# A change to a kernel

A Trainium2 kernel in Tile for eight cores. Each change is traced through the code before it is run; then its result is given, and at the end why.

## The inputs

From the reference program:

~~~python
kernel_name = 'mk_prb_d1_jaxref_r8_7e4c6c'
~~~

The reference program's inputs, by name, type and shape, before any split over the cores:

~~~text
L0_attn_hidden_states: bfloat16 [4, 1024, 128]
L0_attn_Wq: bfloat16 [1024, 128]
L0_attn_Wk: bfloat16 [1024, 128]
L0_attn_Wv: bfloat16 [1024, 128]
L0_attn_Wa: bfloat16 [16, 128]
L0_attn_ba: bfloat16 [16]
L0_attn_Wb: bfloat16 [16, 128]
L0_attn_bb: bfloat16 [16]
L0_attn_conv_q_w: bfloat16 [1024, 1, 4]
L0_attn_conv_q_b: bfloat16 [1024]
L0_attn_conv_k_w: bfloat16 [1024, 1, 4]
L0_attn_conv_k_b: bfloat16 [1024]
L0_attn_conv_v_w: bfloat16 [1024, 1, 4]
L0_attn_conv_v_b: bfloat16 [1024]
L0_attn_Wg: bfloat16 [1024, 128]
L0_attn_bg: bfloat16 [1024]
L0_attn_Wo: bfloat16 [128, 1024]
L0_ffn_gate_w: bfloat16 [128, 8]
L0_ffn_gate_b: bfloat16 [8]
L0_ffn_w1: bfloat16 [8, 128, 512]
L0_ffn_b1: bfloat16 [8, 512]
L0_ffn_w2: bfloat16 [8, 512, 128]
L0_ffn_b2: bfloat16 [8, 128]
~~~

## The kernel

This version passes the check below.

~~~python
from concourse import mybir
import concourse.bass as bass
from concourse.kernels.custom_comms.mesh import tile_mesh_allgather_device
F32 = mybir.dt.float32
BF = mybir.dt.bfloat16
ALU = mybir.AluOpType
ACTF = mybir.ActivationFunctionType
AX = mybir.AxisListType
GROUP = [list(range(8))]
NEG = -30000.0
def input_shard_spec():
    b = ("core_a", "core_b")
    spec = {"L0_attn_hidden_states": (b, None, None), "L0_attn_Wo": (None, "hbm")}
    for n in ("Wq", "Wk", "Wv", "Wa", "Wb", "Wg"):
        spec["L0_attn_" + n] = ("hbm", None)
    for n in ("conv_q_w", "conv_k_w", "conv_v_w"):
        spec["L0_attn_" + n] = ("hbm", None, None)
    for n in ("conv_q_b", "conv_k_b", "conv_v_b", "bg", "ba", "bb"):
        spec["L0_attn_" + n] = ("hbm",)
    spec["L0_ffn_w1"] = ("hbm", None, None)
    spec["L0_ffn_w2"] = ("hbm", None, None)
    spec["L0_ffn_b1"] = ("hbm", None)
    spec["L0_ffn_b2"] = ("hbm", None)
    return spec
def bc(ap, shape):
    return ap.to_broadcast(shape)
def kernel(tc, ins, outs):
    nc = tc.nc
    A = {k[8:]: v for k, v in ins.items() if k.startswith("L0_attn_")}
    M = {k[7:]: v for k, v in ins.items() if k.startswith("L0_ffn_")}
    out = outs[0]
    NT = 8
    pid = nc.vector.partition_id()
    import contextlib
    st = contextlib.ExitStack()
    with st:
        P = lambda name, bufs=1: st.enter_context(tc.sbuf_pool(name=name, bufs=bufs))
        cst = P("cst")
        per = P("per")
        wk = P("wk", 2)
        w1p = P("w1p", 1)
        dr = st.enter_context(tc.tile_pool(name="dr", bufs=1, space=bass.MemoryType.DRAM))
        ps = st.enter_context(tc.psum_pool(name="ps", bufs=1))
        NB = {"n": 3, "s": 3, "g": 2}
        def psum(shape, dt=F32, tag="g"):
            return ps.tile(shape, dt, name="ps_" + tag, tag=tag, bufs=NB[tag])
        V, S, G, T = nc.vector, nc.scalar, nc.gpsimd, nc.tensor
        x = per.tile([128, NT, 128], BF, name="x")
        nc.sync.dma_start(out=x[:], in_=A["hidden_states"][0].rearrange("(n p) d -> p n d", p=128))
        wrawt = per.tile([128, 4, 4, 128], BF, name="wrawt", tag="wraw")
        wraw = {}
        cw = {}
        for n in ("k", "v", "q"):
            cw[n] = per.tile([128, 4, 4], BF, name="cw" + n)
            (nc.scalar if n == "k" else nc.gpsimd).dma_start(out=cw[n][:], in_=A[f"conv_{n}_w"].rearrange("(t p) o k -> p t (o k)", p=128))
        for n in ("k", "v", "q", "g"):
            wraw[n] = wrawt[:, "kvqg".index(n)]
            eng = nc.sync if n in "vg" else nc.scalar
            eng.dma_start(out=wraw[n], in_=A["W" + n].rearrange("(t p) d -> p t d", p=128))
        ones = cst.tile([128, 512], BF, name="ones")
        V.memset(ones[:], 1.0)
        ident = cst.tile([128, 128], BF, name="ident")
        G.affine_select(ident[:], ones[:, 0:128], pattern=[[-1, 128]], compare_op=ALU.is_equal, fill=0.0, base=0, channel_multiplier=1)
        wab = per.tile([16, 128], BF, name="wab")
        nc.sync.dma_start(out=wab[0:8, :], in_=A["Wa"][:, :])
        nc.sync.dma_start(out=wab[8:16, :], in_=A["Wb"][:, :])
        bab = per.tile([1, 16], BF, name="bab")
        nc.sync.dma_start(out=bab[:, 0:8], in_=A["ba"][None, :])
        nc.sync.dma_start(out=bab[:, 8:16], in_=A["bb"][None, :])
        brow = per.tile([128, 2, 512], BF, name="brow")
        G.memset(brow[:], 0.0)
        nc.scalar.dma_start(out=brow[0:1, 0, :], in_=A["conv_k_b"][None, :])
        nc.scalar.dma_start(out=brow[0:1, 1, :], in_=A["conv_v_b"][None, :])
        gw = per.tile([128, 8], BF, name="gw")
        nc.sync.dma_start(out=gw[:], in_=M["gate_w"][:, :])
        gb = per.tile([1, 8], BF, name="gb")
        nc.sync.dma_start(out=gb[:], in_=M["gate_b"][None, :])
        wo = per.tile([128, 4, 128], BF, name="wo")
        nc.sync.dma_start(out=wo[:], in_=A["Wo"].rearrange("d (t c) -> d t c", c=128))
        bcol_b = per.tile([128, 2, 4], BF, name="bcol_b")
        nc.gpsimd.dma_start(out=bcol_b[:, 0, :], in_=A["conv_q_b"].rearrange("(t p) -> p t", p=128))
        nc.gpsimd.dma_start(out=bcol_b[:, 1, :], in_=A["bg"].rearrange("(t p) -> p t", p=128))
        mb1b = per.tile([128, 4, 4], BF, name="mb1b")
        nc.gpsimd.dma_start(out=mb1b[:], in_=M["b1"].rearrange("e (f p) -> p e f", p=128))
        mb2 = per.tile([4, 128], BF, name="mb2")
        nc.sync.dma_start(out=mb2[:], in_=M["b2"][:, :])
        mw = per.tile([128, 2, 2048], BF, name="mw", tag="mw")
        mw1 = mw[:, 0].rearrange("p (e f) -> p e f", e=4)
        mw2 = mw[:, 1].rearrange("p (e f d) -> p e f d", e=4, f=4)
        nc.sync.dma_start(out=mw1, in_=M["w1"].rearrange("e d f -> d e f"))
        nc.sync.dma_start(out=mw2, in_=M["w2"].rearrange("e (f p) d -> p e f d", p=128))
        blk = cst.tile([128, 128], BF, name="blk")
        G.memset(blk[:], 0.0)
        G.memset(blk[0:64, 0:64], 1.0)
        G.memset(blk[64:128, 64:128], 1.0)
        tri = cst.tile([128, 128], BF, name="tri")
        G.affine_select(tri[:], blk[:], pattern=[[1, 128]], compare_op=ALU.is_ge, fill=0.0, base=0, channel_multiplier=-1)
        strl = cst.tile([128, 128], BF, name="strl")
        G.affine_select(strl[:], blk[:], pattern=[[-1, 128]], compare_op=ALU.is_gt, fill=0.0, base=0, channel_multiplier=1)
        negm = cst.tile([128, 512], BF, name="negm")
        for i in range(4):
            G.tensor_scalar(negm[:, i * 128:(i + 1) * 128], tri[:], -NEG, NEG, ALU.mult, ALU.add)
        act = {"cls": None, "prev": [], "cur": []}
        def tab(cls, bi):
            if act["cls"] != cls:
                act["prev"], act["cur"], act["cls"] = act["cur"], [], cls
            for p in act["prev"]:
                tc.add_manual_dep(bi.ins, p.ins.name, mybir.DependencyInfo(mybir.DependencyClass.NoSync, mybir.DependencyReason.DATA), reason="act table phase")
            act["cur"].append(bi)
            return bi
        gates = {}
        def gate(key, bi):
            if key in gates:
                tc.add_manual_dep(bi.ins, gates[key].ins.name, mybir.DependencyInfo(mybir.DependencyClass.NoSync, mybir.DependencyReason.DATA), reason="order on one engine")
            return bi
        def rsqrt(dst, src, shape, nm):
            y = wk.tile(shape, F32, name="rs_y" + nm, bufs=1)
            t = wk.tile(shape, F32, name="rs_t" + nm, bufs=1)
            V.tensor_scalar(y[:].bitcast(mybir.dt.int32), src.bitcast(mybir.dt.int32), -0.5, 1597463007.0, ALU.mult, ALU.add)
            for it in range(3):
                V.tensor_tensor(t[:], y[:], y[:], ALU.mult)
                V.tensor_tensor(t[:], t[:], src, ALU.mult)
                V.tensor_scalar(t[:], t[:], -0.5, 1.5, ALU.mult, ALU.add)
                V.tensor_tensor(dst if it == 2 else y[:], y[:], t[:], ALU.mult)
        stats = wk.tile([128, NT, 6], F32, name="stats")
        mv = per.tile([128, NT, 2], F32, name="mv")
        for n in range(NT):
            V.bn_stats(stats[:, n, :], x[:, n, :])
            V.bn_aggr(mv[:, n, :], stats[:, n, :])
        rstd = per.tile([128, NT], F32, name="rstd")
        vpe = wk.tile([128, NT], F32, name="vpe")
        V.tensor_scalar(vpe[:], mv[:, :, 1], 1e-5, None, ALU.add)
        rsqrt(rstd[:], vpe[:], [128, NT], "l")
        xn = per.tile([128, NT, 128], BF, name="xn", tag="xn")
        xnT = per.tile([128, 3 + 1024], BF, name="xnT")
        V.memset(xnT[:, 0:3], 0.0)
        xT = per.tile([128, 1024], BF, name="xT", tag="xn")
        for hf in range(2):
            pt = psum([128, 4, 128], BF, "s")
            for n4 in range(4):
                n = hf * 4 + n4
                V.tensor_scalar(xn[:, n, :], x[:, n, :], mv[:, n, 0:1], rstd[:, n:n + 1], ALU.subtract, ALU.mult)
                T.transpose(pt[:, n4, :], xn[:, n, :], ident[:])
            V.tensor_copy(xnT[:, 3 + hf * 512:3 + hf * 512 + 512], pt[:].rearrange("p a b -> p (a b)"))
        wabT = per.tile([128, 16], BF, name="wabT")
        pt = psum([128, 16], BF, "g")
        T.transpose(pt[:], wab[:], ident[0:16, 0:16])
        V.tensor_copy(wabT[:], pt[:])
        pz = psum([128, NT, 16], F32, "g")
        for n in range(NT):
            T.matmul(pz[:, n, :], lhsT=xnT[:, 3 + n * 128:3 + (n + 1) * 128], rhs=wabT[:], start=(n == 0), stop=False, skip_group_check=True)
            T.matmul(pz[:, n, :], lhsT=ones[0:1, 0:128], rhs=bab[:], start=False, stop=True, skip_group_check=True)
        sp = per.tile([128, NT, 16], F32, name="sp")
        z = wk.tile([128, NT, 16], F32, name="z")
        V.tensor_scalar(z[:], pz[:], -1.0, None, ALU.mult)
        az = wk.tile([128, NT, 16], F32, name="az")
        S.activation(az[:], z[:], ACTF.Abs)
        tab("e0", S.activation(az[:], az[:], ACTF.Exp, scale=-1.0))
        tab("l0", S.activation(az[:], az[:], ACTF.Ln, bias=1.0))
        V.tensor_scalar(z[:], z[:], 0.0, None, ALU.max)
        V.tensor_tensor(sp[:], z[:], az[:], ALU.add)
        la = per.tile([128, NT, 8], BF, name="la")
        V.tensor_scalar(la[:], sp[:, :, 0:8], -1.0, None, ALU.mult)
        WTt = per.tile([128, 3, 4, 4, 128], BF, name="WTt", tag="wtt")
        WT = {}
        k_ = 0
        for n in ("k", "v", "q"):
            WT[n] = WTt[:, "kvq".index(n)]
            for ct in range(4):
                dg = wk.tile([128, 4, 128], BF, name="dg", tag="GB", bufs=4)
                V.tensor_tensor(dg[:], bc(ident[:, None, :], [128, 4, 128]), bc(cw[n][:, ct, :, None], [128, 4, 128]), ALU.mult)
                pw = psum([128, 4, 128], F32, "n")
                T.matmul(pw[:], lhsT=wraw[n][:, ct, :], rhs=dg[:], start=True, stop=True)
                if n == "v" and ct % 2:
                    V.tensor_copy(WT[n][:, :, ct, :], pw[:])
                else:
                    S.copy(WT[n][:, :, ct, :], pw[:])
                k_ += 1
        bcol = per.tile([128, 2, 4], F32, name="bcol")
        G.tensor_copy(bcol[:], bcol_b[:])
        mb1 = per.tile([128, 4, 4], F32, name="mb1")
        G.tensor_copy(mb1[:], mb1b[:])
        pg = psum([128, 2, 64], F32, "g")
        T.matmul(pg[:, 0, :], lhsT=tri[:], rhs=la[:].rearrange("p n h -> p (n h)"), start=True, stop=True)
        T.matmul(pg[:, 1, :], lhsT=strl[:], rhs=la[:].rearrange("p n h -> p (n h)"), start=True, stop=True)
        gam = per.tile([128, 2, NT, 8], F32, name="gam")
        tab("e1", S.activation(gam[:].rearrange("p a n h -> p a (n h)"), pg[:], ACTF.Exp))
        sqb = per.tile([128, NT, 8], F32, name="sqb")
        tab("e1", S.activation(sqb[:], sp[:, :, 8:16], ACTF.Exp, scale=-0.5))
        Kr = per.tile([128, NT, 512], BF, name="Kr")
        Vr = per.tile([128, NT, 512], BF, name="Vr")
        KQT = per.tile([128, 2, 4, 1024], BF, name="KQT")
        GT = per.tile([128, 4, 1024], BF, name="GT", tag="gt")
        yg = GT
        Krv = Kr[:].rearrange("p n (h d) -> p n h d", h=8)
        Vrv = Vr[:].rearrange("p n (h d) -> p n h d", h=8)
        ss = per.tile([128, NT, 8], F32, name="ss")
        rho = per.tile([128, NT, 8], F32, name="rho")
        xy = per.tile([128, 2, NT, 8], F32, name="xy")
        NH = 4
        Hbs = [per.tile([128, 4, 128], BF, name=f"Hb{i}") for i in range(NH)]
        Tec = per.tile([128, 32, 64], BF, name="Tec")
        TTec = per.tile([128, 32, 64], BF, name="TTec")
        TTe = per.tile([128, 32, 128], BF, name="TTe", tag="tte")
        Xf = [per.tile([128, 8, 128], BF, name=f"Xf{i}") for i in range(2)]
        X2f = [per.tile([128, 8, 128], BF, name=f"X2f{i}") for i in range(2)]
        TT2f = [per.tile([128, 8, 128], BF, name=f"TT2f{i}") for i in range(3)]
        AIT = per.tile([128, 32, 128], BF, name="AIT")
        PTs = [per.tile([128, 32, 128], BF, name="PT0", tag="pt0"), None]
        Es, GBs, tl, W2, cpts = {}, {}, {}, {}, {}
        def first(key, bi, done):
            if not done:
                gate(key, bi)
            return True
        def proj_kv(n, tg="n"):
            d = n < 4
            for j, w in enumerate(("k", "v")):
                pk = psum([128, 512], F32, tg)
                for k in range(4):
                    d = first("pk", T.matmul(pk[:], lhsT=xnT[:, n * 128 + k:n * 128 + k + 128], rhs=WT[w][:, k, :, :], start=(k == 0), stop=False), d)
                T.matmul(pk[:], lhsT=ones[:, 0:128], rhs=brow[:, j, :], start=False, stop=True)
                tab("s0", S.activation((Kr, Vr)[j][:, n, :], pk[:], ACTF.Silu))
                yield
        def proj_q(hf, tg="n"):
            d = hf == 0
            for ct in range(4):
                pq = psum([128, 512], F32, tg)
                for k in range(4):
                    d = first("pk", T.matmul(pq[:], lhsT=WT["q"][:, k, ct, :], rhs=xnT[:, hf * 512 + k:hf * 512 + k + 512], start=(k == 0), stop=(k == 3)), d)
                tab("s0", S.activation(KQT[:, 1, ct, hf * 512:hf * 512 + 512], pq[:], ACTF.Silu, bias=bcol[:, 0, ct:ct + 1]))
                yield
        def proj_g(tg="n"):
            d = False
            for ct in range(4):
                for hf in range(2):
                    pq = psum([128, 512], F32, tg)
                    d = first("pk", T.matmul(pq[:], lhsT=WgT[:, ct, :], rhs=xnT[:, 3 + hf * 512:3 + hf * 512 + 512], start=True, stop=True), d)
                    tab("s0", S.activation(GT[:, ct, hf * 512:hf * 512 + 512], pq[:], ACTF.Silu, bias=bcol[:, 1, ct:ct + 1]))
                    yield
        def ssq(n):
            key = "none" if n < 4 else "t0"
            ksq = wk.tile([128, 512], BF, name="ksq")
            if n < 4:
                S.activation(ksq[:], Kr[:, n], ACTF.Square)
            else:
                G.tensor_tensor(ksq[:], Kr[:, n], Kr[:, n], ALU.mult)
            gate(key, V.tensor_reduce(ss[:, n], ksq[:].rearrange("p (h d) -> p h d", h=8), AX.X, ALU.add))
            V.tensor_scalar(ss[:, n], ss[:, n], 1e-24, None, ALU.max)
            rsqrt(rho[:, n], ss[:, n], [128, 8], "k")
            V.tensor_tensor(rho[:, n], rho[:, n], sqb[:, n], ALU.mult)
            scale(V, Krv[:, n], Krv[:, n], rho[:, n])
            yield
        def scale(eng, dst, src, sc):
            return eng.tensor_tensor(dst, src, bc(sc[:, :, None], [128, 8, 64]), ALU.mult)
        def sumsq(which, n, sq):
            pq = psum([128, 8, 64], F32, "gs"[1 - which])
            for h in range(8):
                T.matmul(pq[:, h, :], lhsT=Es[n][:, h, :], rhs=sq[:, h, :], start=(h == 0), stop=True, skip_group_check=True)
            V.tensor_reduce(xy[:, which, n, :], pq[:], AX.X, ALU.max)
        def prepE(n, cls):
            le = wk.tile([128, 8, 128], BF, name="le", bufs=2)
            gates[f"le{n}"] = (V if n in (1, 3) else G).tensor_tensor(le[:], bc(tri[:, None, :], [128, 8, 128]), bc(la[:, n, :, None], [128, 8, 128]), ALU.mult)
            if n < 6:
                E = wk.tile([128, 8, 128], BF, name="E", bufs=5)
            else:
                E = wtb[:, 32 + (n - 6) * 8:40 + (n - 6) * 8, :]
            Es[n] = E
            for i in range(2):
                pe = psum([128, 512], F32, "g")
                T.matmul(pe[:], lhsT=strl[:], rhs=le[:, i * 4:i * 4 + 4, :], start=True, stop=False)
                T.matmul(pe[:], lhsT=ident[:], rhs=negm[:], start=False, stop=True)
                tab(cls, S.activation(E[:, i * 4:i * 4 + 4, :].rearrange("p a b -> p (a b)"), pe[:], ACTF.Exp))
            yield
            lx = wk.tile([128, 8, 64], BF, name="lx", bufs=1)
            gates[f"lx{n}"] = G.tensor_copy(lx[:], bc(la[:, n, :, None], [128, 8, 64]))
            pb = psum([128, 4, 128], F32, "g")
            for hp in range(4):
                T.matmul(pb[:, hp, :], lhsT=lx[:, 2 * hp:2 * hp + 2, :].rearrange("p r d -> p (r d)"), rhs=tri[:], start=True, stop=True)
            GBs[n] = wk.tile([128, 4, 128], BF, name="GB", tag="GB", bufs=4)
            tab(cls, S.activation(GBs[n][:], pb[:], ACTF.Exp))
            yield
        def prepK(n, tg):
            t0 = n * 128
            g0 = (n % 4) * 8
            E, PT = Es[n], PTs[n // 4]
            pt = psum([128, 4, 128], BF, tg)
            for hp in range(4):
                T.transpose(pt[:, hp, :], Kr[:, n, hp * 128:hp * 128 + 128], ident[:])
            S.copy(KQT[:, 0, :, t0:t0 + 128], pt[:])
            yield
            for j, dst in enumerate((AIT, PT)):
                for par in range(2):
                    rows = slice(par * 64, par * 64 + 64)
                    pm = psum([128, 4, 128], F32, tg)
                    for hp in range(4):
                        gates["pk" if n < 4 else "pk1"] = T.matmul(pm[:, hp, :], lhsT=KQT[rows, 0, hp, t0:t0 + 128], rhs=KQT[rows, j, hp, t0:t0 + 128], start=True, stop=True)
                    V.tensor_tensor(dst[:, g0 + par:g0 + 8:2, :], pm[:], E[:, par:8:2, :], ALU.mult)
                    yield
                if j == 0:
                    if n % 4 == 0:
                        cpts[n // 4] = wk.tile([128, 32, 32], BF, name="cpt", tag="cT", bufs=1)
                    for q in range(4):
                        r = slice(q * 32, q * 32 + 32)
                        V.tensor_copy(cpts[n // 4][r, g0:g0 + 8, :], AIT[r, g0:g0 + 8, q * 32:q * 32 + 32])
                    G.affine_select(AIT[:, g0:g0 + 8, :], AIT[:, g0:g0 + 8, :], pattern=[[0, 8], [-1, 128]], compare_op=ALU.not_equal, fill=1.0, base=0, channel_multiplier=1)
        def prepL(n):
            t0 = n * 128
            ksq = wk.tile([128, 8, 64], BF, name="ksq")
            gate(("t0", "t1")[n // 4], V.tensor_tensor(ksq[:], Krv[:, n], Krv[:, n], ALU.mult))
            sumsq(1, n, ksq)
            yield
            KG = wk.tile([128, 8, 64], BF, name="KG", bufs=4)
            Kt = wk.tile([128, 8, 64], BF, name="Kt", bufs=4)
            tl[n] = (KG, Kt)
            scale(G, KG[:], Krv[:, n], gam[:, 0, n])
            gate(("t0", "t1")[n // 4], scale(V, Vrv[:, n], Vrv[:, n], sqb[:, n]))
            scale(G, Kt[:], Krv[:, n], gam[:, 1, n])
            gate(("t0", "t1")[n // 4], V.tensor_tensor(KQT[:, 0, :, t0:t0 + 128], KQT[:, 1, :, t0:t0 + 128], GBs[n][:], ALU.mult))
            yield
        def t16(b):
            cpt = cpts[b]
            Ad = wk.tile([128, 33, 32], BF, name="Ad", tag="AT", bufs=1)
            V.transpose(Ad[:, 0:32, :], cpt[:].rearrange("p g t -> p t g"))
            yield
            Td = wk.tile([128, 33, 32], BF, name="Td", bufs=1)
            Tf = Td[:].rearrange("p a b -> p (a b)")
            G.memset(Td[:], 0.0)
            G.memset(Tf[:, 0:1024:33], 1.0)
            def diag16(t):
                return t[:].rearrange("p a b -> p (a b)").rearrange("p (b x) -> p b x", b=2)[:, :, 0:512].rearrange("p b (t s) -> p b t s", s=32)
            Tv, Av = diag16(Td), diag16(Ad)
            for r in range(15):
                m, w = 15 - r, r + 1
                tmp = wk.tile([128, 2, 15, 16], BF, name="tmp", bufs=2)
                V.tensor_tensor(tmp[:, :, 0:m, 0:w], bc(Av[:, :, r + 1:16, r:r + 1], [128, 2, m, w]), bc(Tv[:, :, r:r + 1, 0:w], [128, 2, m, w]), ALU.mult)
                V.tensor_tensor(Tv[:, :, r + 1:16, 0:w], Tv[:, :, r + 1:16, 0:w], tmp[:, :, 0:m, 0:w], ALU.subtract)
                if r % 2:
                    yield
            Tc = wk.tile([128, 32, 32], BF, name="Tc", tag="cT", bufs=1)
            TTc = wk.tile([128, 32, 32], BF, name="TTc", tag="AT", bufs=1)
            V.transpose(TTc[:].rearrange("p g t -> p t g"), Td[:, 0:32, :])
            V.transpose(Tc[:].rearrange("p g s -> p s g"), Td[:, 0:32, :].rearrange("p t s -> p s t"))
            for q in range(4):
                r = slice(q * 32, q * 32 + 32)
                cc_ = (q % 2) * 32
                gates[f"t{b}"] = V.tensor_copy(Tec[r, :, cc_:cc_ + 32], Tc[r, :, :])
                (S.copy if q % 2 else G.tensor_copy)(TTe[r, :, q * 32:q * 32 + 32], TTc[r, :, :])
            for q in range(4):
                r = slice(q * 32, q * 32 + 32)
                cc_ = (q % 2) * 32
                (S.copy if q % 2 else G.tensor_copy)(TTec[r, :, cc_:cc_ + 32], TTc[r, :, :])
            yield
        def newton(n):
            g0 = (n % 4) * 8
            Xc = wk.tile([128, 8, 64], BF, name="Xc", bufs=2)
            T1 = wk.tile([128, 8, 64], BF, name="T1c", bufs=2)
            TT1 = wk.tile([128, 8, 64], BF, name="TT1c", bufs=2)
            X, X2, TT2 = Xf[n % 2], X2f[n % 2], TT2f[n % 3]
            def mm(lhs, rhs):
                pp = psum([128, 8, 64], F32, "n")
                for g in range(8):
                    T.matmul(pp[:, g, :], lhsT=lhs[:, g, :], rhs=rhs[:, g, :], start=True, stop=True)
                return pp
            i2 = bc(ident2[:, None, :], [128, 8, 64])
            a, tec, ttec, tte = AIT[:, g0:g0 + 8], Tec[:, g0:g0 + 8], TTec[:, g0:g0 + 8], TTe[:, g0:g0 + 8]
            lo, hi = slice(0, 64), slice(64, 128)
            pp = mm(a, tec)
            V.tensor_tensor(Xc[:], i2, pp[:], ALU.subtract)
            yield
            for q in (lo, hi):
                G.tensor_copy(X[q, :, q], Xc[q])
            pp = mm(tte, Xc)
            S.copy(T1[:], pp[:])
            yield
            pp = mm(a, T1)
            for q in (lo, hi):
                V.tensor_tensor(X2[q, :, q], bc(ident2[q, None, :], [64, 8, 64]), pp[q], ALU.subtract)
            pp = mm(X, ttec)
            S.copy(TT1[:], pp[:])
            yield
            pp = mm(X2, TT1)
            for q in (lo, hi):
                S.copy(TT2[q, :, q], pp[q])
            yield
            pw = psum([128, 4, 128], F32, "n")
            KG = tl[n][0]
            for par in range(2):
                for hp in range(4):
                    T.matmul(pw[par * 64:par * 64 + 64, hp, :], lhsT=KG[:, 2 * hp + par, :], rhs=TT2[:, 2 * hp + par, :], start=(hp == 0), stop=True, skip_group_check=True)
            WKT = wk.tile([128, 4, 128], BF, name="WKT", bufs=4)
            S.activation(WKT[:], pw[:], ACTF.Copy, scale=-1.0)
            W2[n] = (WKT, TT2)
            yield
        def pair(ap):
            return ap.rearrange("p (h r) d -> p h (r d)", r=2)
        def scan(n):
            WKT, TT2 = W2[n]
            Kt, GB, PT = tl[n][1], GBs[n], PTs[n // 4]
            g0 = (n % 4) * 8
            t0 = n * 128
            U = wk.tile([128, 8, 64], BF, name="U", bufs=2)
            pu = psum([128, 8, 64], F32, "s")
            for h in range(8):
                T.matmul(pu[:, h, :], lhsT=TT2[:, h, :], rhs=Vrv[:, n, h, :], start=(h == 0), stop=False, skip_group_check=True)
            po = None
            first = True
            for cp in range(2):
                c = 2 * n + cp
                H0, H1 = Hbs[c % NH], Hbs[(c + 1) % NH]
                rows = slice(cp * 64, cp * 64 + 64)
                if c < 15:
                    dgm = wk.tile([128, 4, 128], BF, name="dgm", bufs=3)
                    gate("lx3", G.tensor_tensor(dgm[:], bc(ident[:, None, :], [128, 4, 128]), bc(GB[:, :, cp * 64 + 63:cp * 64 + 64], [128, 4, 128]), ALU.mult))
                for hp in range(4):
                    T.matmul(pair(pu[rows])[:, hp, :], lhsT=WKT[:, hp, cp * 64:cp * 64 + 64], rhs=H0[:, hp, :], start=False, stop=True, skip_group_check=True)
                V.tensor_copy(U[rows, 0:4, :], pu[rows, 0:4, :])
                S.copy(U[rows, 4:8, :], pu[rows, 4:8, :])
                yield
                if c < 15:
                    ph = psum([128, 4, 128], F32, "s")
                    for hp in range(4):
                        T.matmul(ph[:, hp, :], lhsT=dgm[:, hp, :], rhs=H0[:, hp, :], start=(hp == 0), stop=False, skip_group_check=True)
                    for hp in range(4):
                        T.matmul(ph[:, hp, :], lhsT=pair(Kt[rows])[:, hp], rhs=pair(U[rows])[:, hp], start=False, stop=True, skip_group_check=True)
                    V.tensor_copy(H1[0:64, :, 0:64], ph[0:64, :, 0:64])
                    S.copy(H1[64:128, :, 64:128], ph[64:128, :, 64:128])
                if po is None:
                    po = psum([128, 4, 128], F32, "s")
                for hp in range(4):
                    T.matmul(po[:, hp, cp * 64:cp * 64 + 64], lhsT=H0[:, hp, :], rhs=KQT[:, 0, hp, t0 + cp * 64:t0 + cp * 64 + 64], start=first, stop=False, skip_group_check=True)
                    first = False
                yield
            usq = wk.tile([128, 8, 64], BF, name="usq", bufs=1)
            S.activation(usq[:], pu[:], ACTF.Square)
            for hp in range(4):
                for par in range(2):
                    T.matmul(po[par * 64:par * 64 + 64, hp, :], lhsT=U[:, 2 * hp + par, :], rhs=PT[:, g0 + 2 * hp + par, :], start=False, stop=True, skip_group_check=True)
            V.tensor_tensor(yg[:, :, t0:t0 + 128], po[:], GT[:, :, t0:t0 + 128], ALU.mult)
            sumsq(0, n, usq)
            yield
        def sequential():
            for ct in range(4):
                for hf in range(2):
                    pq = psum([128, 512], F32, "g")
                    T.matmul(pq[:], lhsT=WgT[:, ct, :], rhs=xnT[:, 3 + hf * 512:3 + hf * 512 + 512], start=True, stop=True)
                    S.activation(GT[:, ct, hf * 512:hf * 512 + 512], pq[:], ACTF.Silu, bias=bcol[:, 1, ct:ct + 1])
            qd = dr.tile([1024, 512], BF, name="qd")
            kd = dr.tile([1024, 512], BF, name="kd")
            ad = dr.tile([1024, 8], F32, name="ad")
            aa = wk.tile([128, NT, 8], F32, name="aa", tag="sxy", bufs=1)
            S.activation(aa[:], sp[:, :, 0:8], ACTF.Exp, scale=-1.0)
            nc.sync.dma_start(out=ad[:, :].rearrange("(n p) h -> p n h", p=128), in_=aa[:])
            VT = KQT[:, 0]
            for n in range(NT):
                pt = psum([128, 4, 128], BF, "g")
                for hp in range(4):
                    T.transpose(pt[:, hp, :], KQT[:, 1, hp, n * 128:n * 128 + 128], ident[:])
                qs = wk.tile([128, 512], BF, name="qs", tag="ksq")
                V.tensor_copy(qs[:], pt[:].rearrange("p a b -> p (a b)"))
                nc.sync.dma_start(out=qd[n * 128:n * 128 + 128, :], in_=qs[:])
                nc.sync.dma_start(out=kd[n * 128:n * 128 + 128, :], in_=Kr[:, n, :])
                pt = psum([128, 4, 128], BF, "g")
                for hp in range(4):
                    T.transpose(pt[:, hp, :], Vr[:, n, hp * 128:hp * 128 + 128], ident[:])
                V.tensor_copy(VT[:, :, n * 128:n * 128 + 128], pt[:])
            f1 = wk.tile([128, 2, 4, 64], F32, name="f1", tag="T1", bufs=1)
            st_, w = f1[:, 0], f1[:, 1]
            V.memset(f1[:], 0.0)
            with tc.For_i(0, 1024, 1) as t:
                kq = wk.tile([128, 2, 4, 64], BF, name="kq", tag="ksq")
                ab = wk.tile([128, 4], F32, name="ab", tag="ab", bufs=1)
                uu = wk.tile([128, 3, 4], F32, name="uu", tag="uu", bufs=1)
                for par in range(2):
                    r = slice(par * 64, par * 64 + 64)
                    for j, d in enumerate((kd, qd)):
                        nc.sync.dma_start(out=kq[r, j], in_=bc(d[bass.ds(t, 1), :].rearrange("o (h r d) -> o r h d", r=2, d=64)[:, par], [64, 4, 64]))
                    nc.sync.dma_start(out=ab[r, :], in_=bc(ad[bass.ds(t, 1), :].rearrange("o (h r) -> o r h", r=2)[:, par], [64, 4]))
                V.tensor_tensor(w, st_, kq[:, 0], ALU.mult)
                V.tensor_reduce(uu[:, 0], w, AX.X, ALU.add)
                V.tensor_tensor(uu[:, 0], uu[:, 0], ab[:], ALU.mult)
                V.tensor_tensor(uu[:, 1], VT[:, :, bass.ds(t, 1)].rearrange("p h o -> p (h o)"), uu[:, 0], ALU.subtract)
                V.tensor_tensor(st_, st_, bc(ab[:, :, None], [128, 4, 64]), ALU.mult)
                V.tensor_tensor(w, kq[:, 0], bc(uu[:, 1, :, None], [128, 4, 64]), ALU.mult)
                V.tensor_tensor(st_, st_, w, ALU.add)
                V.tensor_scalar(st_, st_, -5.0, 5.0, ALU.max, ALU.min)
                V.tensor_tensor(w, st_, kq[:, 1], ALU.mult)
                V.tensor_reduce(uu[:, 2], w, AX.X, ALU.add)
                V.tensor_tensor(yg[:, :, bass.ds(t, 1)], uu[:, 2, :, None], GT[:, :, bass.ds(t, 1)], ALU.mult)
        def drive(*gs):
            gs = [g if isinstance(g, tuple) else (g, 1) for g in gs]
            while gs:
                keep_ = []
                for g, k in gs:
                    alive = True
                    for _ in range(k):
                        if next(g, g) is g:
                            alive = False
                            break
                    if alive:
                        keep_.append((g, k))
                gs = keep_
        def chain(*gs):
            for g in gs:
                yield from (g() if callable(g) else g)
        def both(n):
            gs = [newton(n), prepL(n)]
            while gs:
                gs = [g for g in gs if next(g, g) is not g]
                yield
        def call(f, *a):
            f(*a)
            yield
        drive(chain(*[prepE(n, "e1") for n in range(4)]))
        ident2 = cst.tile([128, 64], F32, name="ident2")
        for q in (0, 64):
            G.tensor_scalar(ident2[q:q + 64, :], ident[q:q + 64, q:q + 64], 2.0, None, ALU.mult)
        utri = cst.tile([128, 128], BF, name="utri")
        G.affine_select(utri[:], ones[:, 0:128], pattern=[[1, 128]], compare_op=ALU.is_ge, fill=0.0, base=0, channel_multiplier=-1)
        srow = cst.tile([128, 2, 128], F32, name="srow")
        for i in range(2):
            G.affine_select(srow[:, i, :], ones[:, 0:128], pattern=[[0, 128]], compare_op=ALU.is_equal, fill=0.0, base=-(i * 64 + 63), channel_multiplier=1)
        ctab = cst.tile([128, 8, 10], F32, name="ctab")
        G.memset(ctab[:], 0.0)
        for b in range(1, 4):
            for r in range(0, 2 * b, 2):
                G.memset(ctab[:, 2 * b:2 * b + 2, r:r + 1], 1.0)
        for p in range(8):
            G.memset(ctab[:, p:p + 1, 8 + p % 2:9 + p % 2], 1.0)
        for i in range(NH):
            G.memset(Hbs[i][:], 0.0)
        for tz in [TTe, Tec, TTec] + Xf + X2f + TT2f:
            gate("lx3", G.memset(tz[:].bitcast(F32), 0.0))
        kv = [proj_kv(n) for n in range(4)]
        WgT = per.tile([128, 4, 128], BF, name="WgT")
        WoT = per.tile([128, 4, 128], BF, name="WoT")
        pt = psum([128, 8, 128], BF, "s")
        for ct in range(4):
            T.transpose(pt[:, ct, :], wraw["g"][:, ct, :], ident[:])
            T.transpose(pt[:, 4 + ct, :], wo[:, ct, :], ident[:])
        V.tensor_copy(WgT[:], pt[:, 0:4, :])
        V.tensor_copy(WoT[:], pt[:, 4:8, :])
        csel = cst.tile([128, 10], F32, name="csel")
        V.tensor_copy(csel[:], ctab[:, bass.ds(pid, 1), :].rearrange("p a b -> p (a b)"))
        for hf in range(2):
            pt = psum([128, 4, 128], BF, "s")
            for n4 in range(4):
                T.transpose(pt[:, n4, :], x[:, hf * 4 + n4, :], ident[:])
            gates["xT"] = V.tensor_copy(xT[:, hf * 512:hf * 512 + 512], pt[:].rearrange("p a b -> p (a b)"))
        wl = per.tile([128, NT, 4], F32, name="wl")
        wlT = per.tile([4, NT, 128], BF, name="wlT")
        acc = per.tile([128, NT, 128], F32, name="acc", tag="wraw")
        gate("le3", V.tensor_scalar(acc[:], x[:], 0.5, None, ALU.mult))
        def moe(hf, e, tg="n"):
            hT = wk.tile([128, 4, 512], BF, name="hT", bufs=1)
            for f in range(4):
                pf = psum([128, 512], F32, tg)
                T.matmul(pf[:], lhsT=mw1[:, e, f * 128:(f + 1) * 128], rhs=xnT[:, 3 + hf * 512:3 + hf * 512 + 512], start=True, stop=True)
                S.activation(hT[:, f, :], pf[:], ACTF.Relu, bias=mb1[:, e, f:f + 1])
                if f == 1:
                    yield
            yield
            po = psum([128, 4, 128], F32, tg)
            for t4 in range(4):
                for f in range(4):
                    T.matmul(po[:, t4, :], lhsT=hT[:, f, t4 * 128:(t4 + 1) * 128], rhs=mw2[:, e, f, :], start=(f == 0 and t4 == 0), stop=(f == 3), skip_group_check=True)
            for t4 in range(4):
                n = hf * 4 + t4
                V.scalar_tensor_tensor(acc[:, n, :], po[:, t4, :], wl[:, n, e:e + 1], acc[:, n, :], ALU.mult, ALU.add)
            yield
        def outproj(dst, n0, nn):
            po = psum([128, 4, 128], F32, "g")
            first = True
            for t4 in range(nn):
                n = n0 + t4
                T.matmul(po[:, t4, :], lhsT=wlT[:, n, :], rhs=mb2[:], start=first, stop=False, skip_group_check=True)
                first = False
                for hp in range(4):
                    T.matmul(po[:, t4, :], lhsT=yg[:, hp, n * 128:(n + 1) * 128], rhs=WoT[:, hp, :], start=False, stop=(hp == 3), skip_group_check=True)
            V.tensor_tensor(dst, po[:, 0:nn, :], acc[:, n0:n0 + nn, :], ALU.add)
        def exchange(part, every):
            tile_mesh_allgather_device(tc, every[:], part[:].rearrange("p n d -> p (n d)"), "R p f -> S p R f", replica_groups=GROUP)
        def finish(every, n0, nn):
            ev = every[:].rearrange("p (b h) (n d) -> p b h n d", h=2, d=128)
            for b in range(0, 4, 2):
                V.tensor_tensor(res[:, b:b + 2, n0:n0 + nn], ev[:, b:b + 2, 0], ev[:, b:b + 2, 1], ALU.add)
                for b_ in (b, b + 1):
                    (nc.sync, nc.scalar)[b_ % 2].dma_start(out=out[b_, n0 * 128:(n0 + nn) * 128].rearrange("(n p) d -> p n d", p=128), in_=res[:, b_, n0:n0 + nn])
        def routing():
            plg = psum([128, NT, 8], F32, "s")
            for n in range(NT):
                T.matmul(plg[:, n, :], lhsT=xT[:, n * 128:(n + 1) * 128], rhs=gw[:], start=(n == 0), stop=True, skip_group_check=True)
            pcs = psum([128, 2, 8], F32, "s")
            T.matmul(pcs[:, 0, :], lhsT=ones[:, 0:128], rhs=gw[:], start=True, stop=True, skip_group_check=True)
            T.matmul(pcs[:, 1, :], lhsT=ones[0:1, 0:128], rhs=gb[:], start=False, stop=True, skip_group_check=True)
            csb = wk.tile([128, 2, 8], F32, name="csb")
            gate("le3", V.tensor_copy(csb[:], pcs[:]))
            lg = per.tile([128, NT, 8], F32, name="lg")
            t8 = wk.tile([128, NT, 8], F32, name="t8")
            gate("le3", V.tensor_tensor(t8[:], bc(mv[:, :, 0:1], [128, NT, 8]), bc(csb[:, 0:1, :], [128, NT, 8]), ALU.mult))
            V.tensor_tensor(lg[:], plg[:], t8[:], ALU.subtract)
            V.tensor_tensor(lg[:], lg[:], bc(rstd[:, :, None], [128, NT, 8]), ALU.mult)
            V.tensor_tensor(lg[:], lg[:], bc(csb[:, 1:2, :], [128, NT, 8]), ALU.add)
            mx = per.tile([128, NT, 8], F32, name="mx")
            for n in range(NT):
                V.max(mx[:, n, :], lg[:, n, :])
            sel = per.tile([128, NT, 8], BF, name="sel")
            V.tensor_tensor(sel[:], lg[:], bc(mx[:, :, 1:2], [128, NT, 8]), ALU.is_ge)
            pr = psum([128, NT + 1, 8], F32, "s")
            T.matmul(pr[:, 0:NT, :], lhsT=utri[:], rhs=sel[:], start=True, stop=False, skip_group_check=True)
            for m in range(NT):
                T.matmul(pr[:, m + 1:NT + 1, :], lhsT=ones[:, 0:128], rhs=bc(sel[:, m:m + 1, :], [128, NT - m, 8]), start=False, stop=(m == NT - 1), skip_group_check=True)
            rk = per.tile([128, NT + 1, 8], F32, name="rk")
            V.tensor_copy(rk[:], pr[:])
            cnt = per.tile([128, 8], F32, name="cnt")
            V.tensor_copy(cnt[:], rk[:, NT, :])
            call = per.tile([128, 8, 8], F32, name="call")
            tile_mesh_allgather_device(tc, call[:], cnt[:], "R p f -> S p R f", replica_groups=GROUP)
            pre = wk.tile([128, 8, 8], F32, name="pre")
            V.tensor_tensor(pre[:], call[:], bc(csel[:, 0:8, None], [128, 8, 8]), ALU.mult)
            pfx = wk.tile([128, 8], F32, name="pfx")
            V.tensor_reduce(pfx[:], pre[:].rearrange("p r e -> p e r"), AX.X, ALU.add)
            V.tensor_tensor(rk[:, 0:NT, :], rk[:, 0:NT, :], bc(pfx[:, None, :], [128, NT, 8]), ALU.add)
            keep = wk.tile([128, NT, 8], F32, name="keep")
            V.tensor_scalar(keep[:], rk[:, 0:NT, :], 640.0, None, ALU.is_le)
            V.tensor_tensor(keep[:], keep[:], sel[:], ALU.mult)
            ex = wk.tile([128, NT, 8], F32, name="ex")
            V.tensor_tensor(ex[:], lg[:], bc(mx[:, :, 0:1], [128, NT, 8]), ALU.subtract)
            tab("e1", S.activation(ex[:], ex[:], ACTF.Exp))
            den = wk.tile([128, NT], F32, name="den")
            V.tensor_tensor(den[:], mx[:, :, 1], mx[:, :, 0], ALU.subtract)
            tab("e1", S.activation(den[:], den[:], ACTF.Exp))
            V.tensor_scalar(den[:], den[:], 1.0, None, ALU.add)
            V.reciprocal(den[:], den[:])
            V.tensor_tensor(ex[:], ex[:], keep[:], ALU.mult)
            V.tensor_tensor(ex[:], ex[:], bc(den[:, :, None], [128, NT, 8]), ALU.mult)
            wl2 = wk.tile([128, NT, 4], F32, name="wl2")
            V.tensor_scalar(wl[:], ex[:, :, 0:4], csel[:, 8:9], None, ALU.mult)
            V.tensor_scalar(wl2[:], ex[:, :, 4:8], csel[:, 9:10], None, ALU.mult)
            V.tensor_tensor(wl[:], wl[:], wl2[:], ALU.add)
            wlb = per.tile([128, NT, 4], BF, name="wlb")
            V.tensor_copy(wlb[:], wl[:])
            pt = psum([4, NT, 128], BF, "s")
            for n in range(NT):
                T.transpose(pt[:, n, :], wlb[:, n, :], ident[:])
            V.tensor_copy(wlT[:], pt[:])
            yield
        drive(routing())
        drive(chain(kv[0], ssq(0), kv[1], proj_q(0), ssq(1), kv[2], prepK(0, "g"), ssq(2), kv[3], prepK(1, "g"), ssq(3), prepK(2, "g"), prepK(3, "g")))
        drive(t16(0))
        drive(chain(*[proj_kv(n, "s") for n in range(4, 8)], proj_q(1, "s"), proj_g("s")))
        drive(chain(moe(0, 0, "s"), moe(0, 1, "s")))
        wtb = per.tile([128, 48, 128], BF, name="wtb", tag="wtt")
        PTs[1] = wtb[:, 0:32, :]
        drive(both(0))
        drive(chain(*[(lambda n=n: scan(n)) for n in range(4)]),
              (chain(*[both(n) for n in range(1, 4)],
                     *[g for n in range(4, 8) for g in (prepE(n, "e2"), ssq(n), prepK(n, "g"))], t16(1)), 4))
        drive(chain(moe(0, 2), moe(0, 3), *[moe(1, e) for e in range(4)]))
        drive(both(4))
        part0 = per.tile([128, 4, 128], BF, name="part0")
        part1 = per.tile([128, 3, 128], BF, name="part1")
        part2 = per.tile([128, 1, 128], BF, name="part2")
        ev0 = per.tile([128, 8, 512], BF, name="ev0", tag="pt0")
        evx = per.tile([128, 4096], BF, name="evx", tag="tte")
        ev1 = evx[:, 0:3072].rearrange("p (r f) -> p r f", r=8)
        ev2 = evx[:, 3072:4096].rearrange("p (r f) -> p r f", r=8)
        def send(part, ev, n0, nn):
            outproj(part[:], n0, nn)
            exchange(part, ev)
        def recv(ev, n0, nn):
            finish(ev, n0, nn)
        def early():
            send(part0, ev0, 0, 4)
            yield
        drive(chain(*[(lambda n=n: scan(n)) for n in range(4, 7)]),
              (chain(*[both(n) for n in range(5, 8)]), 2),
              chain(early()))
        res = per.tile([128, 4, NT, 128], BF, name="res", tag="mw")
        drive((lambda: scan(7))(), call(send, part1, ev1, 4, 3), call(recv, ev0, 0, 4))
        send(part2, ev2, 7, 1)
        recv(ev1, 4, 3)
        recv(ev2, 7, 1)
        pse = psum([128, 2, 128], F32, "g")
        pga = psum([128, 2, 64], F32, "g")
        for i in range(2):
            T.matmul(pga[:, i, :], lhsT=srow[:, i, :], rhs=gam[:, 0].rearrange("p n h -> p (n h)"), start=(i == 0), stop=True, skip_group_check=True)
            T.matmul(pse[:, i, :], lhsT=srow[:, i, :], rhs=xy[:].rearrange("p a n h -> p (a n h)"), start=(i == 0), stop=True, skip_group_check=True)
        gend = wk.tile([128, 2, 8, 17], F32, name="gend", bufs=1)
        xend = wk.tile([128, 2, 8, 17], F32, name="xend", bufs=1)
        car = wk.tile([128, 2, 8, 17], F32, name="car", bufs=1)
        V.memset(gend[:, :, :, 0:1], 0.0)
        V.memset(xend[:, :, :, 0:1], 0.0)
        for i in range(2):
            for a in range(2):
                V.tensor_copy(gend[:, a, :, 1 + i:17:2], pga[:, i, :].rearrange("p (n h) -> p h n", h=8))
                V.tensor_copy(xend[:, a, :, 1 + i:17:2], pse[:, i, a * 64:a * 64 + 64].rearrange("p (n h) -> p h n", h=8))
        V.tensor_tensor_scan(car[:].rearrange("p a h c -> p (a h c)"), gend[:].rearrange("p a h c -> p (a h c)"), xend[:].rearrange("p a h c -> p (a h c)"), 0.0, ALU.mult, ALU.add)
        sxy = wk.tile([128, 2, NT, 8], F32, name="sxy", bufs=1)
        for i in range(2):
            r = slice(i * 64, i * 64 + 64)
            for a in range(2):
                V.tensor_tensor(sxy[r, a], car[r, a, :, i:16:2].rearrange("p h n -> p n h"), gam[r, 0], ALU.mult)
        V.tensor_tensor(sxy[:], sxy[:], xy[:], ALU.add)
        okt = wk.tile([128, NT * 8], F32, name="okt", bufs=1)
        V.tensor_tensor(okt[:], sxy[:, 0].rearrange("p n h -> p (n h)"), sxy[:, 1].rearrange("p n h -> p (n h)"), ALU.mult)
        V.tensor_scalar(okt[:], okt[:], 4.95 * 4.95, None, ALU.is_le)
        okm = per.tile([128, 8], BF, name="okm", bufs=1)
        V.tensor_reduce(okm[:], okt[:].rearrange("p (n h) -> p h n", h=8), AX.X, ALU.min)
        okall = per.tile([128, 8, 8], BF, name="okall")
        tile_mesh_allgather_device(tc, okall[:], okm[:], "R p f -> S p R f", replica_groups=GROUP)
        okc = wk.tile([1, 1], F32, name="okc", bufs=1)
        pok = psum([1, 64], F32, "g")
        T.matmul(pok[:], lhsT=ones[:, 0:1], rhs=okall[:].rearrange("p a b -> p (a b)"), start=True, stop=True)
        V.tensor_reduce(okc[:], pok[:], AX.X, ALU.add)
        oki = wk.tile([1, 1], mybir.dt.int32, name="oki", bufs=1)
        V.tensor_copy(oki[:], okc[:])
        nok = nc.values_load(oki[0:1, 0:1], min_val=0, max_val=8192)
        with tc.If(nok < 8192):
            sequential()
            for a_ in ((part0, ev0, 0, 4), (part1, ev1, 4, 3), (part2, ev2, 7, 1)):
                send(*a_)
                recv(*a_[1:])
~~~

## The check

Each version is built for the chip and then run in the instruction-level simulator with its race detector on. The run must end, and the outputs must be finite and agree with the reference within bounds. A version can fail by a data race, a semaphore race, a deadlock, NaN or inf, wrong values, a read of memory that it has not written, or a refusal by the build. The simulator fills memory that was never written with NaN and refuses most reads of bytes that still belong to an earlier tile. Tile gives a tile its slot at its first write; tiles of one tag take their slots in the order in which the code first writes them, while other ready work may be reordered; a deadlock over slots is found when the kernel is built.

## Change 1, to the kernel above

~~~diff
--- before.py
+++ after.py
@@ -163,8 +163,7 @@
         V.tensor_scalar(la[:], sp[:, :, 0:8], -1.0, None, ALU.mult)
         WTt = per.tile([128, 3, 4, 4, 128], BF, name="WTt", tag="wtt")
         WT = {}
-        k_ = 0
-        for n in ("k", "v", "q"):
+        def wprep(n):
             WT[n] = WTt[:, "kvq".index(n)]
             for ct in range(4):
                 dg = wk.tile([128, 4, 128], BF, name="dg", tag="GB", bufs=4)
@@ -175,7 +174,8 @@
                     V.tensor_copy(WT[n][:, :, ct, :], pw[:])
                 else:
                     S.copy(WT[n][:, :, ct, :], pw[:])
-                k_ += 1
+        wprep("k")
+        wprep("v")
         bcol = per.tile([128, 2, 4], F32, name="bcol")
         G.tensor_copy(bcol[:], bcol_b[:])
         mb1 = per.tile([128, 4, 4], F32, name="mb1")
@@ -238,7 +238,7 @@
                     tab("s0", S.activation(GT[:, ct, hf * 512:hf * 512 + 512], pq[:], ACTF.Silu, bias=bcol[:, 1, ct:ct + 1]))
                     yield
         def ssq(n):
-            key = "none" if n < 4 else "t0"
+            key = "none" if n < 4 else "x0"
             ksq = wk.tile([128, 512], BF, name="ksq")
             if n < 4:
                 S.activation(ksq[:], Kr[:, n], ACTF.Square)
@@ -306,16 +306,16 @@
         def prepL(n):
             t0 = n * 128
             ksq = wk.tile([128, 8, 64], BF, name="ksq")
-            gate(("t0", "t1")[n // 4], V.tensor_tensor(ksq[:], Krv[:, n], Krv[:, n], ALU.mult))
+            gate(("t0", "x0", "x0", "x0", "t1", "x4", "x4", "x4")[n], V.tensor_tensor(ksq[:], Krv[:, n], Krv[:, n], ALU.mult))
             sumsq(1, n, ksq)
             yield
             KG = wk.tile([128, 8, 64], BF, name="KG", bufs=4)
             Kt = wk.tile([128, 8, 64], BF, name="Kt", bufs=4)
             tl[n] = (KG, Kt)
             scale(G, KG[:], Krv[:, n], gam[:, 0, n])
-            gate(("t0", "t1")[n // 4], scale(V, Vrv[:, n], Vrv[:, n], sqb[:, n]))
+            gate(("t0", "x0", "x0", "x0", "t1", "x4", "x4", "x4")[n], scale(V, Vrv[:, n], Vrv[:, n], sqb[:, n]))
             scale(G, Kt[:], Krv[:, n], gam[:, 1, n])
-            gate(("t0", "t1")[n // 4], V.tensor_tensor(KQT[:, 0, :, t0:t0 + 128], KQT[:, 1, :, t0:t0 + 128], GBs[n][:], ALU.mult))
+            gate(("t0", "x0", "x0", "x0", "t1", "x4", "x4", "x4")[n], V.tensor_tensor(KQT[:, 0, :, t0:t0 + 128], KQT[:, 1, :, t0:t0 + 128], GBs[n][:], ALU.mult))
             yield
         def t16(b):
             cpt = cpts[b]
@@ -338,17 +338,15 @@
                     yield
             Tc = wk.tile([128, 32, 32], BF, name="Tc", tag="cT", bufs=1)
             TTc = wk.tile([128, 32, 32], BF, name="TTc", tag="AT", bufs=1)
+            V.transpose(Tc[:].rearrange("p g s -> p s g"), Td[:, 0:32, :].rearrange("p t s -> p s t"))
             V.transpose(TTc[:].rearrange("p g t -> p t g"), Td[:, 0:32, :])
-            V.transpose(Tc[:].rearrange("p g s -> p s g"), Td[:, 0:32, :].rearrange("p t s -> p s t"))
-            for q in range(4):
-                r = slice(q * 32, q * 32 + 32)
-                cc_ = (q % 2) * 32
-                gates[f"t{b}"] = V.tensor_copy(Tec[r, :, cc_:cc_ + 32], Tc[r, :, :])
-                (S.copy if q % 2 else G.tensor_copy)(TTe[r, :, q * 32:q * 32 + 32], TTc[r, :, :])
-            for q in range(4):
-                r = slice(q * 32, q * 32 + 32)
-                cc_ = (q % 2) * 32
-                (S.copy if q % 2 else G.tensor_copy)(TTec[r, :, cc_:cc_ + 32], TTc[r, :, :])
+            qs = [(slice(q * 32, q * 32 + 32), q * 32, (q % 2) * 32) for q in range(4)]
+            for r, c0, c1 in qs:
+                V.tensor_copy(Tec[r, :, c1:c1 + 32], Tc[r, :, :])
+            for r, c0, c1 in qs:
+                gates[f"t{b}"] = V.tensor_copy(TTe[r, :, c0:c0 + 32], TTc[r, :, :])
+            for r, c0, c1 in qs:
+                (S.copy if c1 else G.tensor_copy)(TTec[r, :, c1:c1 + 32], TTc[r, :, :])
             yield
         def newton(n):
             g0 = (n % 4) * 8
@@ -374,7 +372,7 @@
             yield
             pp = mm(a, T1)
             for q in (lo, hi):
-                V.tensor_tensor(X2[q, :, q], bc(ident2[q, None, :], [64, 8, 64]), pp[q], ALU.subtract)
+                gates[f"x{n}"] = V.tensor_tensor(X2[q, :, q], bc(ident2[q, None, :], [64, 8, 64]), pp[q], ALU.subtract)
             pp = mm(X, ttec)
             S.copy(TT1[:], pp[:])
             yield
@@ -499,6 +497,13 @@
                     if alive:
                         keep_.append((g, k))
                 gs = keep_
+        def pri(off, g):
+            g = g() if callable(g) else g
+            while True:
+                with tc.high_priority(off):
+                    if next(g, g) is g:
+                        return
+                yield
         def chain(*gs):
             for g in gs:
                 yield from (g() if callable(g) else g)
@@ -511,6 +516,7 @@
             f(*a)
             yield
         drive(chain(*[prepE(n, "e1") for n in range(4)]))
+        wprep("q")
         ident2 = cst.tile([128, 64], F32, name="ident2")
         for q in (0, 64):
             G.tensor_scalar(ident2[q:q + 64, :], ident[q:q + 64, q:q + 64], 2.0, None, ALU.mult)
@@ -644,19 +650,19 @@
                 T.transpose(pt[:, n, :], wlb[:, n, :], ident[:])
             V.tensor_copy(wlT[:], pt[:])
             yield
-        drive(routing())
+        drive(pri(-1500, routing()))
         drive(chain(kv[0], ssq(0), kv[1], proj_q(0), ssq(1), kv[2], prepK(0, "g"), ssq(2), kv[3], prepK(1, "g"), ssq(3), prepK(2, "g"), prepK(3, "g")))
-        drive(t16(0))
-        drive(chain(*[proj_kv(n, "s") for n in range(4, 8)], proj_q(1, "s"), proj_g("s")))
-        drive(chain(moe(0, 0, "s"), moe(0, 1, "s")))
+        drive(pri(1000, t16(0)))
+        drive(pri(-1200, chain(*[proj_kv(n, "s") for n in range(4, 8)], proj_q(1, "s"), proj_g("s"))))
+        drive(pri(-3000, chain(moe(0, 0, "s"), moe(0, 1, "s"))))
         wtb = per.tile([128, 48, 128], BF, name="wtb", tag="wtt")
         PTs[1] = wtb[:, 0:32, :]
-        drive(both(0))
+        drive(pri(1000, both(0)))
         drive(chain(*[(lambda n=n: scan(n)) for n in range(4)]),
               (chain(*[both(n) for n in range(1, 4)],
-                     *[g for n in range(4, 8) for g in (prepE(n, "e2"), ssq(n), prepK(n, "g"))], t16(1)), 4))
-        drive(chain(moe(0, 2), moe(0, 3), *[moe(1, e) for e in range(4)]))
-        drive(both(4))
+                     *[g for n in range(4, 8) for g in (prepE(n, "e2"), ssq(n), prepK(n, "g"))], pri(1000, t16(1))), 4))
+        drive(pri(-1000, chain(moe(0, 2), moe(0, 3), *[moe(1, e) for e in range(4)])))
+        drive(pri(1000, both(4)))
         part0 = per.tile([128, 4, 128], BF, name="part0")
         part1 = per.tile([128, 3, 128], BF, name="part1")
         part2 = per.tile([128, 1, 128], BF, name="part2")
~~~

### Trace

1. The hunks in order, without judgement.
   - a: the weight-preparation loop becomes `def wprep(n)`. `k_` goes. `wprep("k")` and `wprep("v")` run in place. Touches `WTt`, `dg` (pool `wk`, tag "GB", bufs 4) and PSUM tag "n".
   - b: the `ssq` key for n >= 4 goes from "t0" to "x0".
   - c: the three gates in `prepL` take their key from an eight-entry tuple.
   - d: the tail of `t16`: order of the two transposes, `TTe` copies moved to the vector engine, `gates["t{b}"]` moved to those copies.
   - e: `newton` records `gates["x{n}"]` at the `X2` subtraction.
   - f: a new generator `pri` using `tc.high_priority(off)`.
   - g: `wprep("q")` runs after `drive(chain(*[prepE(n, "e1") for n in range(4)]))`.
   - h: `drive` calls are wrapped in `pri` with offsets from -3000 to 1000.

2. Hunk a, names. `WT["q"]` is now set only by `wprep("q")`. Its readers are in `proj_q`: `lhsT=WT["q"][:, k, ct, :]`. That generator body runs in the drive after `drive(pri(-1500, routing()))`, which follows `wprep("q")`. `WT`, `WTt`, `wraw`, `cw` and `ident` are closed over and exist. `k_` has no other reader in the kernel. The names close.

3. Hunk a, PSUM. `pw = psum([128, 4, 128], F32, "n")` is 2048 bytes, one bank, tag "n" with 3 slots. The four `pw` tiles of "q" now come after the eight of "k" and "v", and before the first `pk` of `kv[0]`. Each is freed by its own copy into `WT[n]`, so the tag order itself holds nothing up. What can hold a `pw` is only its input `dg`, taken up next.

4. Hunks a and g, tag "GB". Does every tile of this tag still obtain a slot? The tag has two users, both in `wk` with `bufs=4`:
   - `dg = wk.tile([128, 4, 128], BF, name="dg", tag="GB", bufs=4)`
   - `GBs[n] = wk.tile([128, 4, 128], BF, name="GB", tag="GB", bufs=4)` in `prepE`.

   First-write order before the change: `dg` 0..11 (k, v, q), then `GBs[0..3]`. Each `dg` dies at its matmul, so tiles 12..15 get the four slots and may stay long.

   First-write order after the change: `dg` 0..3 (k), `dg` 4..7 (v), then `GBs[0]`, `GBs[1]`, `GBs[2]`, `GBs[3]`, then `dg` 8..11 (q). The `drive` over the four `prepE` generators runs each to exhaustion, including the part after its first `yield` where `GBs[n]` is written by `tab(cls, S.activation(GBs[n][:], pb[:], ACTF.Exp))`. So all four are first written, in code order, before `wprep("q")` begins.

   The eight k and v tiles free their slots at their matmuls, and tiles 8..11 of the tag (`GBs[0..3]`) fill all four slots. Tile 12, the first `dg` of "q", needs one of `GBs[0..3]` to be released.

5. When is a `GBs` slot released? Readers of `GBs[0]`:
   - `prepL(0)`: `V.tensor_tensor(KQT[:, 0, :, t0:t0 + 128], KQT[:, 1, :, t0:t0 + 128], GBs[n][:], ALU.mult)`.
   - `scan(0)`: `GB = GBs[n]`, read for `dgm` with `bc(GB[:, :, cp * 64 + 63:cp * 64 + 64], ...)` for cp 0 and 1.

   A release depends on all accessors of the tile. For n = 1, 2, 3 the same two places read `GBs[n]`.

6. Can `prepL(0)` run without "q"? Its operand `KQT[:, 1, :, 0:128]` is written in `proj_q(0)` by `S.activation(KQT[:, 1, ct, hf * 512:hf * 512 + 512], pq[:], ACTF.Silu, ...)`. `pq` comes from matmuls with `lhsT=WT["q"][:, k, ct, :]`, for ct = 0..3 over all k. Each `WT["q"][:, :, ct, :]` is written from the `pw` of that ct, and `pw` needs its `dg`. For ct = 0 that is tile 12 of the tag.
   - `dg` (q, ct 0) waits for the release of a `GBs[n]`, n in 0..3.
   - That release waits for `prepL(n)`, hence for `KQT[:, 1, :, n*128:n*128+128]`; all four n lie in columns 0..511, which `proj_q(0)` writes.
   - `proj_q(0)` waits for `WT["q"]`, hence for `dg` (q, ct 0).

   The cycle holds for every choice of n, so no `GBs` tile can go first.

7. Can scheduling freedom break the ring? Other ready work may be reordered, but tiles of one tag are first written in the order in which the code writes them, so `dg` (q) cannot overtake `GBs[3]`. The priorities from `pri` do not wrap `prepE` or `wprep`, and a priority cannot make a slot that is not free. No fifth slot exists: both calls say `bufs=4`. The finding stands: a deadlock over slots.

8. Hunks b, c, e, keys. `gates["x0"]` is set in `newton(0)` during `both(0)`; `ssq(4)` and `prepL(1..3)` are traced later. `gates["x4"]` is set in `both(4)`, and `prepL(5..7)` come afterwards. `gates["t0"]` and `gates["t1"]` are set in `t16(0)` and `t16(1)`, both traced before `both(0)` and `both(4)`. Each edge runs from a vector instruction to an earlier-traced vector instruction, and the `X2` subtraction of chunk 0 needs nothing from `prepL(1)` or `ssq(4)`. These close.

9. Hunk d. `Tc` (tag "cT") follows `cpt`, and `TTc` (tag "AT") follows `Ad`. `cpt` is last read by the transpose into `Ad`, and `Ad` by the multiplies of the r loop, all before both transposes. The two tiles have different tags, so their swap changes no order within a tag. `V.tensor_copy(TTe[r, :, c0:c0 + 32], TTc[r, :, :])` writes the same bytes as before, [32, 32, 32] on matching partitions in SBUF, and the vector engine may do so. For `TTec`, `S.copy if c1` picks odd q as before.

10. Hunks f and h. `pri` advances its generator once inside `with tc.high_priority(off)` and then yields, so each trip does the same tracing. `drive` accepts it as a generator. What `high_priority` does with a negative offset is not printed; the finding does not rest on it.

11. Weighing. Steps 4 to 7 give a cycle certain on every schedule: four `GB` slots hold `GBs[0..3]`, the next tile is a `dg` for "q", and those four are released only after work that needs "q". A slot deadlock is found while the kernel is built, before anything is simulated. No competing fault was found in the other hunks. Forecast: the build reports a deadlock.

Verdict before the run: it deadlocks (chance of passing: 3 in 100).

### Result

The version deadlocked.

~~~text
concourse.bass_interp.DeadlockException: Deadlock detected!
Tile Td_1999 (needed by I-2000, InstMemset from kernel.py::327) is waiting for a slot of tag 'Td' (without tag= or offset=, a tile's tag is its name) of pool 'wk' (bufs=1); all of that tag's slots are held by Td_907.
Tile acc_503 (needed by I-504, InstTensorScalarPtr from kernel.py::558) is waiting for a slot of tag 'wraw' of pool 'per' (bufs=1); all of that tag's slots are held by wrawt_115.
Tile dg_416 (needed by I-417, InstTensorTensor from kernel.py::170) is waiting for a slot of tag 'GB' of pool 'wk' (bufs=4); all of that tag's slots are held by GB_354, GB_374, GB_394, GB_414.
Tile lx_1690 (needed by I-1691, InstTensorCopy from kernel.py::275) is waiting for a slot of tag 'lx' (without tag= or offset=, a tile's tag is its name) of pool 'wk' (bufs=1); all of that tag's slots are held by lx_1577.
Tile dgm_1699 (needed by I-1700, InstTensorTensor from kernel.py::411) is waiting for a slot of tag 'dgm' (without tag= or offset=, a tile's tag is its name) of pool 'wk' (bufs=3); all of that tag's slots are held by dgm_1240, dgm_1393, dgm_1596.
Tile le_1780 (needed by I-1781, InstTensorTensor from kernel.py::262) is waiting for a slot of tag 'le' (without tag= or offset=, a tile's tag is its name) of pool 'wk' (bufs=2); all of that tag's slots are held by le_1566, le_1679.
If the tiles on a line above must be live at the same time, raise bufs= for their tag or give some of them another tag.
Core 0, ins I-419, InstMatmult from kernel.py::172 deadlocked waiting for instruction I-417, InstTensorTensor from kernel.py::170 to complete in instruction I-419
Core 0, ins I-420, InstTensorCopy from kernel.py::176 deadlocked waiting for instruction I-419, InstMatmult from kernel.py::172 to complete in instruction I-420
Core 0, ins I-422, InstTensorTensor from kernel.py::170 deadlocked waiting for instruction I-417, InstTensorTensor from kernel.py::170 to start in instruction I-422
[cut]
~~~

## Trying a fix

Steps 4 to 6 found this fault: the message's `dg_416`, from `wprep("q")`, waits for tag 'GB' of pool 'wk', whose 4 slots `GB_354`, `GB_374`, `GB_394` and `GB_414` are `GBs[0..3]`. The late `dg` tiles need slots that nobody holds then.

~~~diff
--- before.py
+++ after.py
@@ -167,5 +167,5 @@
             WT[n] = WTt[:, "kvq".index(n)]
             for ct in range(4):
-                dg = wk.tile([128, 4, 128], BF, name="dg", tag="GB", bufs=4)
+                dg = wk.tile([128, 4, 128], BF, name="dg", tag="WKT" if n == "q" else "GB", bufs=4)
                 V.tensor_tensor(dg[:], bc(ident[:, None, :], [128, 4, 128]), bc(cw[n][:, ct, :, None], [128, 4, 128]), ALU.mult)
                 pw = psum([128, 4, 128], F32, "n")
~~~

The four q tiles take the four slots of `WKT`, which has the same shape and is otherwise first written in `newton(0)`. Each `dg` is released after its matmul, before that write is due, so the ring is gone and no SBUF is added. The other waits printed come from work behind it. What remains is that the new keys or offsets of `pri` hide a second fault, which steps 8 to 10 make unlikely. Chance of passing: 88 in 100.

The patched version passed the check.

The run confirms that the q tiles fit in the slots of `WKT` and that no second fault shows with the key, `t16` and `pri` hunks in place; no run tested those hunks alone, and the patched version was not run on a chip. The patch cures the fault and keeps the late `wprep("q")`. In exchange, the `WKT` writes in `newton` now wait for the q matmuls to release those slots.

## Why change 1 failed

The rule comes from the stated check: a tile takes its slot at its first write, and first writes of one tag keep code order. A tag therefore deadlocks when all its slots are held by tiles whose last readers need the tile that waits.

Before the change all twelve `dg` tiles came before `GBs[0..3]`, and each died at its matmul. No short-lived tile then waited behind one that lives until `scan(n)`.

On a chip. The build stops while the instructions are being ordered, so no program exists and nothing reaches a chip.

The trace in hindsight. Steps 4 to 7 decided it, and they hold. The counts bear them out: eight `dg` and four `GBs` before the ninth `dg`, four slots, and columns 0 to 511 covering n = 0 to 3.

Step 10 left the meaning of a negative `high_priority` offset open because it is not printed. The patched version keeps the `pri` calls, the key changes of step 8 and the `t16` tail of step 9. Its pass shows that together they do not break this check.

To carry over. When a change alters the order in which tiles of one tag are first written, list the tag's first writes in the new order. Wherever a tile finds all slots held, check whether every holder's release depends, directly or through other work, on the tile that waits.
